# Attention softmax sums: even and odd heads interleaved by partition, with numerators and denominators gathered by DMA instead of masked adds

A Trainium2 kernel in raw Bass, reviewed for correctness before it was run.

## The reference

~~~python
import numpy as np
import jax
import jax.numpy as jnp
def _softmax(x, axis=-1):
    return jax.nn.softmax(x, axis=axis)
def _gelu(x):
    return jax.nn.gelu(x, approximate=True)
def _silu(x):
    return jax.nn.silu(x)
def _sigmoid(x):
    return jax.nn.sigmoid(x)
def _layernorm(x, axis=-1, eps=1e-05):
    m = jnp.mean(x, axis=axis, keepdims=True)
    v = jnp.var(x, axis=axis, keepdims=True)
    return (x - m) / jnp.sqrt(v + eps)
def _scatter_add(tgt, idx, src, axis=0):
    return tgt.at[idx].add(src)
def _segment_sum(src, seg, n):
    return jax.ops.segment_sum(src, seg, n)
kernel_name = 'mk_macaron_d1_jaxref_r8_a55335'
def setup_inputs(seed: int=0):
    np.random.seed(seed)
    _w = jnp.asarray
    def _L0_attn_setup():
        import math
        import jax, jax.numpy as jnp
        import numpy as np
        NUM_HEADS = 32
        HIDDEN = 512
        HEAD_DIM = HIDDEN // NUM_HEADS
        NEG_INF = -1e+30
        def _alibi_slopes(n: int) -> jnp.ndarray:
            cp2 = 2 ** math.floor(math.log2(n))
            base = 2.0 ** (-2.0 ** (-(math.log2(cp2) - 3)))
            slopes = base ** np.arange(1, cp2 + 1, dtype=np.float64)
            if cp2 != n:
                extra_base = 2.0 ** (-2.0 ** (-(math.log2(2 * cp2) - 3)))
                rem = min(cp2, n - cp2)
                extra = extra_base ** np.arange(1, 1 + 2 * rem, 2, dtype=np.float64)
                slopes = np.concatenate([slopes, extra])
            return jnp.asarray(slopes, dtype=jnp.float32)
        key = jax.random.key(seed)
        k1, k2, k3 = jax.random.split(key, 3)
        B, S = (2, 256)
        hidden_states = jax.random.normal(k1, (B, S, HIDDEN), dtype=jnp.float32)
        Wqkv = jax.random.normal(k2, (HIDDEN, NUM_HEADS * HEAD_DIM + 2 * HEAD_DIM), dtype=jnp.float32) * 0.02
        Wo = jax.random.normal(k3, (HIDDEN, HIDDEN), dtype=jnp.float32) * 0.02
        return {'hidden_states': hidden_states, 'Wqkv': Wqkv, 'Wo': Wo}
    _L0_attn_in = _L0_attn_setup()
    def _L0_ffn_setup():
        import jax, jax.numpy as jnp
        import numpy as np
        HIDDEN = 512
        INTER = 1376
        GROUP = 128
        B, S = (4, 256)
        NIB = jnp.uint32(15)
        def _pack_rows(nib):
            r = nib.reshape(-1, 8, nib.shape[-1])
            shifts = (jnp.arange(8, dtype=jnp.uint32) * 4)[None, :, None]
            return jnp.sum(r << shifts, axis=1, dtype=jnp.uint32)
        def _pack_cols(nib):
            r = nib.reshape(nib.shape[0], -1, 8)
            shifts = (jnp.arange(8, dtype=jnp.uint32) * 4)[None, None, :]
            return jnp.sum(r << shifts, axis=2, dtype=jnp.uint32)
        def _dequant(qw, qz, sc, g_idx):
            shifts = jnp.arange(8, dtype=jnp.uint32) * 4
            wq = qw[:, None, :] >> shifts[None, :, None] & NIB
            wq = wq.reshape(-1, qw.shape[1]).astype(jnp.float32)
            zq = qz[:, :, None] >> shifts[None, None, :] & NIB
            zq = zq.reshape(qz.shape[0], -1).astype(jnp.float32) + 1.0
            return sc[g_idx] * (wq - zq[g_idx])
        key = jax.random.key(seed)
        ks = jax.random.split(key, 7)
        n_groups = HIDDEN // GROUP
        n_groups_d = INTER // GROUP
        x = jax.random.normal(ks[0], (B, S, HIDDEN), jnp.float32)
        nib_w_gu = jax.random.randint(ks[1], (HIDDEN, 2 * INTER), 0, 16).astype(jnp.uint32)
        nib_z_gu = jax.random.randint(ks[2], (n_groups, 2 * INTER), 0, 15).astype(jnp.uint32)
        qweight_gu = _pack_rows(nib_w_gu)
        qzeros_gu = _pack_cols(nib_z_gu)
        scales_gu = jax.random.uniform(ks[3], (n_groups, 2 * INTER), jnp.float32, 0.005, 0.02)
        g_idx_gu = jnp.arange(HIDDEN, dtype=jnp.int32) // GROUP
        nib_w_d = jax.random.randint(ks[4], (INTER, HIDDEN), 0, 16).astype(jnp.uint32)
        nib_z_d = jax.random.randint(ks[5], (n_groups_d, HIDDEN), 0, 15).astype(jnp.uint32)
        qweight_down = _pack_rows(nib_w_d)
        qzeros_down = _pack_cols(nib_z_d)
        scales_down = jax.random.uniform(ks[6], (n_groups_d, HIDDEN), jnp.float32, 0.005, 0.02)
        g_idx_down = jnp.arange(INTER, dtype=jnp.int32) // GROUP
        return {'x': x, 'qweight_gu': qweight_gu, 'qzeros_gu': qzeros_gu, 'scales_gu': scales_gu, 'g_idx_gu': g_idx_gu, 'qweight_down': qweight_down, 'qzeros_down': qzeros_down, 'scales_down': scales_down, 'g_idx_down': g_idx_down}
    _L0_ffn_in = _L0_ffn_setup()
    _d = {'L0_attn_hidden_states': _L0_attn_in['hidden_states'], 'L0_attn_Wqkv': _L0_attn_in['Wqkv'], 'L0_attn_Wo': _L0_attn_in['Wo'], 'L0_ffn_qweight_gu': _L0_ffn_in['qweight_gu'], 'L0_ffn_qzeros_gu': _L0_ffn_in['qzeros_gu'], 'L0_ffn_scales_gu': _L0_ffn_in['scales_gu'], 'L0_ffn_g_idx_gu': _L0_ffn_in['g_idx_gu'], 'L0_ffn_qweight_down': _L0_ffn_in['qweight_down'], 'L0_ffn_qzeros_down': _L0_ffn_in['qzeros_down'], 'L0_ffn_scales_down': _L0_ffn_in['scales_down'], 'L0_ffn_g_idx_down': _L0_ffn_in['g_idx_down']}
    _x0 = _d['L0_attn_hidden_states']
    _d['L0_attn_hidden_states'] = jax.random.normal(jax.random.fold_in(jax.random.key(seed), 1), (4, 256, 512), dtype=_x0.dtype)
    del _x0
    return _d
def reference(L0_attn_hidden_states, L0_attn_Wqkv, L0_attn_Wo, L0_ffn_qweight_gu, L0_ffn_qzeros_gu, L0_ffn_scales_gu, L0_ffn_g_idx_gu, L0_ffn_qweight_down, L0_ffn_qzeros_down, L0_ffn_scales_down, L0_ffn_g_idx_down):
    def _L0_attn_ref(hidden_states, Wqkv, Wo):
        import math
        import jax, jax.numpy as jnp
        import numpy as np
        NUM_HEADS = 32
        HIDDEN = 512
        HEAD_DIM = HIDDEN // NUM_HEADS
        NEG_INF = -1e+30
        def _alibi_slopes(n: int) -> jnp.ndarray:
            cp2 = 2 ** math.floor(math.log2(n))
            base = 2.0 ** (-2.0 ** (-(math.log2(cp2) - 3)))
            slopes = base ** np.arange(1, cp2 + 1, dtype=np.float64)
            if cp2 != n:
                extra_base = 2.0 ** (-2.0 ** (-(math.log2(2 * cp2) - 3)))
                rem = min(cp2, n - cp2)
                extra = extra_base ** np.arange(1, 1 + 2 * rem, 2, dtype=np.float64)
                slopes = np.concatenate([slopes, extra])
            return jnp.asarray(slopes, dtype=jnp.float32)
        B, S, H = hidden_states.shape
        nH, d = (NUM_HEADS, HEAD_DIM)
        scale = d ** (-0.5)
        qkv = hidden_states @ Wqkv
        q = qkv[..., :nH * d].reshape(B, S, nH, d)
        k = qkv[..., nH * d:nH * d + d]
        v = qkv[..., nH * d + d:]
        scores = jnp.einsum('bqhd,bkd->bhqk', q, k) * scale
        pos_q = jnp.arange(S)[:, None]
        pos_k = jnp.arange(S)[None, :]
        slopes = _alibi_slopes(nH)
        alibi = slopes[:, None, None] * (pos_k - pos_q).astype(jnp.float32)
        causal = pos_k <= pos_q
        scores = jnp.where(causal[None, None], scores + alibi[None], NEG_INF)
        probs = jax.nn.softmax(scores, axis=-1)
        attn = jnp.einsum('bhqk,bkd->bqhd', probs, v).reshape(B, S, H)
        return attn @ Wo
    def _L0_ffn_ref(x, qweight_gu, qzeros_gu, scales_gu, g_idx_gu, qweight_down, qzeros_down, scales_down, g_idx_down):
        import jax, jax.numpy as jnp
        import numpy as np
        HIDDEN = 512
        INTER = 1376
        GROUP = 128
        B, S = (4, 256)
        NIB = jnp.uint32(15)
        def _pack_rows(nib):
            r = nib.reshape(-1, 8, nib.shape[-1])
            shifts = (jnp.arange(8, dtype=jnp.uint32) * 4)[None, :, None]
            return jnp.sum(r << shifts, axis=1, dtype=jnp.uint32)
        def _pack_cols(nib):
            r = nib.reshape(nib.shape[0], -1, 8)
            shifts = (jnp.arange(8, dtype=jnp.uint32) * 4)[None, None, :]
            return jnp.sum(r << shifts, axis=2, dtype=jnp.uint32)
        def _dequant(qw, qz, sc, g_idx):
            shifts = jnp.arange(8, dtype=jnp.uint32) * 4
            wq = qw[:, None, :] >> shifts[None, :, None] & NIB
            wq = wq.reshape(-1, qw.shape[1]).astype(jnp.float32)
            zq = qz[:, :, None] >> shifts[None, None, :] & NIB
            zq = zq.reshape(qz.shape[0], -1).astype(jnp.float32) + 1.0
            return sc[g_idx] * (wq - zq[g_idx])
        w_gu = _dequant(qweight_gu, qzeros_gu, scales_gu, g_idx_gu)
        inter = jnp.einsum('bsh,hf->bsf', x, w_gu)
        gate, up = (inter[..., :INTER], inter[..., INTER:])
        h = jax.nn.silu(gate) * up
        w_d = _dequant(qweight_down, qzeros_down, scales_down, g_idx_down)
        return jnp.einsum('bsf,fh->bsh', h, w_d)
    x = L0_attn_hidden_states
    x = x + 0.5 * _L0_ffn_ref(_layernorm(x, axis=-1), L0_ffn_qweight_gu, L0_ffn_qzeros_gu, L0_ffn_scales_gu, L0_ffn_g_idx_gu, L0_ffn_qweight_down, L0_ffn_qzeros_down, L0_ffn_scales_down, L0_ffn_g_idx_down)
    x = x + _L0_attn_ref(_layernorm(x, axis=-1), L0_attn_Wqkv, L0_attn_Wo)
    x = x + 0.5 * _L0_ffn_ref(_layernorm(x, axis=-1), L0_ffn_qweight_gu, L0_ffn_qzeros_gu, L0_ffn_scales_gu, L0_ffn_g_idx_gu, L0_ffn_qweight_down, L0_ffn_qzeros_down, L0_ffn_scales_down, L0_ffn_g_idx_down)
    return x
_drawn_inputs = setup_inputs
def setup_inputs(seed=0):
    import zlib
    import numpy as np
    out = dict(_drawn_inputs(seed))
    spreads = {}
    factors = {}
    for name, (base, spread) in spreads.items():
        noise = np.random.default_rng([zlib.crc32(name.encode()), seed]).standard_normal(out[name].shape)
        drawn = base * np.exp(spread * noise) if base else spread * noise
        out[name] = jnp.asarray(drawn.astype(out[name].dtype))
    for name, factor in factors.items():
        out[name] = (out[name] * factor).astype(out[name].dtype)
    return out
~~~

## The kernel before

This version passed the check below.

Parts that the change does not touch are left out, as marked.

~~~python
from contextlib import ExitStack
import numpy as np
import concourse.bass as bass
from concourse import mybir
F32 = mybir.dt.float32
F32R = mybir.dt.float32r
I32 = mybir.dt.int32
U8 = mybir.dt.uint8
BF16 = mybir.dt.bfloat16
ALU = mybir.AluOpType
ACT = mybir.ActivationFunctionType
AX_X = mybir.AxisListType.X
P = 128
EPS = 1e-5
STEP = 32
def alibi_slopes(n):
    cp2 = 2 ** int(np.floor(np.log2(n)))
    base = 2.0 ** (-2.0 ** (-(np.log2(cp2) - 3)))
    return [float(np.float32(v)) for v in base ** np.arange(1, n + 1, dtype=np.float64)]
class Steps:
    def __init__(self, eng, sem, base=0):
        self.eng, self.sem, self.base, self.n = eng, sem, base, 0
# ... lines 23 to 27 left out
def macaron_block(nc, x_in, w_qkv, w_o, qw_gu, qz_gu, sc_gu, gi_gu, qw_d, qz_d, sc_d, gi_d, out):
    B, S, D = x_in.shape
    T = B * S
    HD = (w_qkv.shape[1] - D) // 2
    NH = D // HD
    F = qw_d.shape[0] * 8
    G_GU, G_D = sc_gu.shape[0], sc_d.shape[0]
    TT = T // P
    KT = D // P
    NJ = (F + P - 1) // P
    HALF = 4 * P
    NHALF = T // HALF
    SEC = (0, 3, 7, NJ)
    SECW = (SEC[1] * P, (SEC[2] - SEC[1]) * P, F - SEC[2] * P)
    NO = NH // 8
    NU = 3 * NO
    NS = NH // 2
    KP_J = SEC[1]
    ROWS1 = list(range(SEC[1], NJ)) + list(range(SEC[1]))
    SLOPES = alibi_slopes(NH)
    WPR = F // 8
# ... lines 49 to 53 left out
    spill = [None] + [nc.dram_tensor(f"gate_up_part{n}", (P, 2 * KT * 2 * SECW[n]), F32, kind="Internal").ap()
                      for n in (1, 2)]
    spill_d = nc.dram_tensor("down_part", (P, 2 * 2 * D), F32, kind="Internal").ap()
    s_rows = [nc.dram_tensor(f"scale_rows{n}", (G_GU, 2 * w), F32, kind="Internal").ap()
              for n, w in enumerate(SECW)]
    z_rows = [nc.dram_tensor(f"zero_rows{n}", (G_GU, 2 * w // 4), F32, kind="Internal").ap()
              for n, w in enumerate(SECW)]
    q_rows = nc.dram_tensor("q_rows", (B, 2, P, KT * S), F32, kind="Internal").ap()
    slope_rows = nc.dram_tensor("slope_rows", (2, HD, NS * S), F32, kind="Internal").ap()
    d_rows = nc.dram_tensor("down_rows", (G_D, D + D // 4), F32, kind="Internal").ap()
# ... lines 64 to 79 left out
    causal = place("causal", [P, P], BF16, 2)
    pid = place("pid", [P, 4], I32, 4)
    pmask = place("pmask", [P, 8], F32, 4)
    kmask = place("kmask", [P, 2], F32, 4)
    slope = place("slope", [P, 2, NS], F32, 4)
# ... lines 85 to 99 left out
    zs = [place(f"zs{n}", [P, KT, 2, w], U8, 1) for n, w in enumerate(SECW)]
    at[0] = max(at[0], dq_at + 4 * (KT * (D + 9 * HD) + KT * D + KT * S))
    ff_at = at[0] = (at[0] + 255) // 256 * 256
    sil = place("sil", [P, 2, HALF], F32, 4)
# ... lines 104 to 115 left out
    at[0] = dq_at
    wqkv = place("wqkv", [P, KT, D + 9 * HD], F32, 4)
    wo = place("wo", [P, KT, D], F32, 4)
    xa = place("xa", [P, KT, S], F32, 4)
    assert at[0] <= ff_at
    at[0] = ff_at
    pt_b = place("pt_b", [P, 4, 2, S], F32, 4)
    at_t = place("at_t", [P, 2, KT, S], F32, 4)
    assert at[0] <= tail_at
    qp_a = place("qp_a", [P, NS, S], F32R, 4)
    qst = place("qst", [P, 2, KT, S], F32R, 4)
    steps = place("steps", [P, S], F32R, 4)
    kconst = place("kconst", [P, S], F32, 4)
    vp = place("vp", [P, 3, 2, 2, 2 * HD], F32, 4)
    nm = place("nm", [P, 2, NH], F32, 4)
    two = place("two", [P, 2, S], F32R, 4)
    far_at = tail_at + 2 * KT * 2 * SECW[1] * 4
    assert at[0] <= far_at
    at[0] = far_at
    qp_b = place("qp_b", [P, NS, S], F32R, 4)
    pt_a = place("pt_a", [P, 4, 2, S], F32, 4)
    pt_far = place("pt_far", [P, 4, 2, P], F32, 4)
    num = place("num", [P, S], F32, 4)
    den = place("den", [P, S], F32, 4)
    assert at[0] <= top, (at[0], top)
    at[0] = wd_at + KP_J * 2 * D * 4
    kp = place("kp", [P, 3, 2, S], F32R, 4)
    assert at[0] <= wd_at + (KP_J + 2) * 2 * D * 4
    at[0] = xt_at
# ... lines 145 to 149 left out
    with ctx:
        bank = [ctx.enter_context(nc.psum_tensor(f"bank{n}", [P, 512], F32)) for n in range(6)]
        wide = ctx.enter_context(nc.psum_tensor("bank6_7", [P, 1024], F32))
# ... lines 153 to 155 left out
        def sem(name):
            return ctx.enter_context(nc.semaphore(name))
# ... lines 158 to 165 left out
        raw_d_in = [sem(f"raw_down_loaded{n}") for n in range(2)]
        aw_in = sem("attn_weights_loaded")
        consts = sem("consts_ready")
        pool_step = sem("pool_step")
# ... lines 170 to 223 left out
        q_in = [sem(f"q_rows_placed{b}") for b in range(B)]
        a_s = sem("scores_done")
        a_max = sem("max_ready")
        a_mt = sem("max_transposed")
        a_mhi = sem("max_hi_ready")
        a_mlo = sem("max_lo_ready")
        m_in = [sem(f"max_rows_placed{b}") for b in range(B)]
        a_st = sem("shifted_scores_t_done")
        a_exp = sem("exp_done")
        a_sel = sem("exp_masked")
        a_near = sem("first_keys_times_v")
        a_pv = sem("all_keys_times_v")
        a_even = sem("even_heads_taken")
        a_odd = sem("odd_heads_added")
        a_norm = sem("attn_normed")
        a_y = sem("attn_projected")
        a_x = sem("attn_x_updated")
        stored = sem("out_stored")
        block = ctx.enter_context(nc.Block())
        def tile_no(kind, s, t):
            return {"ffn": 4 * s + t + (8 if s >= 2 else 0), "attn": 8 + 2 * s + t}[kind]
        def jt(s, p):
            return ROWS1[p] if s == 1 else p
        def score_units(b, n):
            first = 2 + n if b == 1 else 4 * n // 3
            count = 1 + (n == 8) if b == 1 else 1 + (n % 3 == 2)
# ... lines 250 to 256 left out
        def out_bank(b, t):
            return bank[6 + t] if b == B - 1 else (bank[1 - t] if b == 0 else bank[t])
        def sums_bank(g):
            return bank[2 + g % 2]
        def normed(b):
# ... lines 262 to 278 left out
        def _(sp):
            def load_raw(j):
                if j >= 3:
                    sp.wait_ge(gu_w, j - 2)
                for e in range(2):
                    src = bass.AP(qw_gu.tensor, j * P, [[2 * F, D // 8], [F, 2], [1, jw(j)]])
                    dst = raw[64 * e:64 * e + 64, j % 3, 0:2 * jw(j)].rearrange("p (g n) -> p g n", g=2)
                    sp.dma_start(dst, src).then_inc(raw_in[j % 3], 16)
            def load_raw_d(j):
                if j >= 2:
                    sp.wait_ge(d_w, j - 1)
                src = bass.AP(qw_d.tensor, j * (P // 8) * D, [[D, jw(j) // 8], [0, 8], [1, D]])
                sp.dma_start(raw_d[0:jw(j), j % 2, :], src).then_inc(raw_d_in[j % 2], 16)
            for t in range(4):
                sp.dma_start(x[:, t, :], x_tiles[t]).then_inc(x_in_s[t], 16)
# ... lines 294 to 313 left out
                        sp.dma_start(x[:, t, :], x_tiles[t]).then_inc(x_in_s[4], 16)
            sp.wait_ge(d_lo, NJ)
            sp.wait_ge(gu_lo, NJ)
            qkv_rows = w_qkv.rearrange("(k p) n -> p k n", p=P)
            sp.dma_start(wqkv[:, :, 0:D], qkv_rows[:, :, 0:D]).then_inc(aw_in, 16)
            sp.dma_start(wqkv[:, :, D + 8 * HD:D + 9 * HD], qkv_rows[:, :, D + HD:D + 2 * HD])\
                .then_inc(aw_in, 16)
            for c in (0, 2, 3, 4, 6, 7):
                cols = slice(D + c * HD, D + (c + 1) * HD)
                sp.dma_start(wqkv[:, :, cols], qkv_rows[:, :, D:D + HD]).then_inc(aw_in, 16)
            wo_rows = w_o.rearrange("(m o r) n -> m r o n", m=4, o=NO)
            for m in range(4):
                sp.dma_start(wo[32 * m:32 * m + 32, :, :], wo_rows[m]).then_inc(aw_in, 16)
            for n in (1, 2):
                part = w_sec[n][:, :, :, :, :].bitcast(F32).rearrange("p a k g n -> p (a k g n)")
                sp.dma_start(spill[n], part).then_inc(spilled, 16)
            d_part = w_d[:, KP_J:KP_J + 2, :, :].bitcast(F32).rearrange("p j a n -> p (j a n)")
            sp.dma_start(spill_d, d_part).then_inc(d_spilled, 16)
            sp.wait_ge(spilled, 32)
            sp.wait_ge(slopes_wide, 1)
            sp.wait_ge(steps_ok, 1)
            for s in range(2):
                for r, part, rows in ((0, 64 * s, 1), (1, 64 * s + 32, 1), (2, 1, 2), (12, 12, 4)):
                    sp.dma_start(slope_rows[s, r:r + rows], qp_a[part:part + rows, :, :].bitcast(F32)
                                 .rearrange("o h q -> o (h q)")).then_inc(slopes_out, 16)
# ... lines 339 to 342 left out
            def constant_rows(b):
                dst = qp[b][:, :, :].bitcast(F32).rearrange("p h q -> p (h q)")
                for s in range(2):
                    sp.dma_start(dst[64 * s + 16:64 * s + 32, :], slope_rows[s]).then_inc(q_in[b], 16)
            def q_to_dram(b, h):
                sp.wait_ge(a_qhi, 2 * b + h + 1)
# ... lines 349 to 353 left out
            def q_to_rows(b, h):
                sp.wait_ge(q_out[b], 64 if b == 1 else 32 * (h + 1))
                dst = qp[b][:, :, :].bitcast(F32).rearrange("p (o m) q -> p o (m q)", o=NO)
                for s in range(2):
                    for row0, part in ((0, 0), (32, 1), (48, 0)):
                        src = bass.AP(q_rows.tensor, ((2 * b + part) * P + HD * s) * KT * S + 2 * h * S,
                                      [[KT * S, HD], [2 * HD * KT * S, NO], [1, 2 * S]])
                        rows = dst[64 * s + row0:64 * s + row0 + HD, :, 2 * h * S:2 * (h + 1) * S]
                        sp.dma_start(rows, src).then_inc(q_in[b], 16)
            constant_rows(0)
            for h in range(2):
# ... lines 365 to 383 left out
            sp.dma_start(d_part, spill_d).then_inc(d_refilled, 16)
            sp.wait_ge(a_pv, NO * B)
            sp.wait_ge(a_norm, NO * B)
            for j in range(SEC[1], NJ):
                n, cols = section(j)
# ... lines 389 to 399 left out
        def _(pool):
# ... lines 401 to 413 left out
            def groups(cols, count):
# ... lines 415 to 419 left out
                st.did(nc.gpsimd.tensor_scalar(g, g, float(count - 1), 0.0, ALU.min, ALU.max))
            def group_of(col):
                return bass.IndirectOffsetOnAxis(ap=gidx[:, col:col + 1], axis=0)
            def gather_scales(n, kt):
# ... lines 424 to 428 left out
            def gather_down(j):
                row = bass.IndirectOffsetOnAxis(ap=gidx[0:jw(j), KT + j:KT + j + 1], axis=0)
                dst = w_d[0:jw(j), j, :, :].rearrange("p a n -> p (a n)")[:, 0:D + D // 4].bitcast(F32)
                nc.gpsimd.indirect_dma_start(dst, None, d_rows, row).then_inc(d_gathered[j], 16)
            pool.wait_ge(gi_sel, 2)
            groups(slice(0, KT), G_GU)
# ... lines 435 to 465 left out
            for c in (1, 5):
                nc.gpsimd.memset(wqkv[:, :, D + c * HD:D + (c + 1) * HD], 0.0).then_inc(w_zeros, 1)
            pool.wait_ge(spilled, 32)
            pool.wait_ge(d_spilled, 16)
# ... lines 470 to 495 left out
            st.wait()
            nc.gpsimd.tensor_tensor(kconst[:, :], kconst[:, :], far, ALU.add).then_inc(k_base, 1)
            pool.wait_ge(k_base, 1)
            nc.gpsimd.memset(vp[:, :, :, :, :], 1.0).then_inc(v_ones, 1)
            for b in range(B):
                for n in range(NU):
# ... lines 502 to 511 left out
        def _(act):
            gu3 = sc_gu.rearrange("r (g n) -> r g n", g=2)
            def scale_rows(n, cols, src):
                act.dma_start(s_rows[n].rearrange("r (g n) -> r g n", g=2)[:, :, cols], gu3[:, :, src])\
                    .then_inc(s_ok[n], 16)
# ... lines 517 to 533 left out
            def xt_high(s, t):
                act.wait_ge(tr_ok, tile_no("ffn", s, t) + 1)
                src = tr_bank(s, t)[:, :].rearrange("p (k n) -> p k n", k=KT)
                nc.scalar.copy(xt[:, 0, :, t * P:(t + 1) * P], src).then_inc(xt_hi, 1)
            def gu_high(j):
                act.wait_ge(gu_w, j + 1)
                nc.scalar.copy(gu_weights(0, j), gu_product(j)).then_inc(gu_hi, 1)
            def d_high(j):
                act.wait_ge(d_w, j + 1)
                nc.scalar.copy(d_weights(0, j), wf[0:jw(j), j % 2, :]).then_inc(d_hi, 1)
            def silu(s, p):
                n = NJ * s + p
# ... lines 546 to 554 left out
            def h_high(s, p):
                n = NJ * s + p
                act.wait_ge(h_ok, n + 1)
                if n >= 2:
                    act.wait_ge(down_ok, n - 1)
                nc.scalar.copy(hs[0:jw(jt(s, p)), n % 2, 0, :], hf[0:jw(jt(s, p)), n % 2, :]).then_inc(h_hi, 1)
            def x_copy(b, t):
                act.wait_ge(tr_ok, tile_no("attn", b, t) + 1)
                nc.scalar.copy(xa[:, :, t * P:(t + 1) * P],
                               ln_bank(b, t)[:, :].rearrange("p (k n) -> p k n", k=KT)).then_inc(a_xt, 1)
            def k_high(b):
# ... lines 566 to 568 left out
                else:
                    act.wait_ge(a_kp, 2 * b)
                nc.scalar.copy(two[:, 0, :], kv_bank(b)[:, 0:S]).then_inc(a_khi, 1)
            def q_high(b, h):
                act.wait_ge(a_q, 2 * b + h + 1)
                if b >= 1 and h == 0:
                    act.wait_ge(q_out[b - 1], 64)
                src = q_bank(b, h)[:, :].rearrange("p (m q) -> p m q", m=2)
                nc.scalar.activation(qst[:, 0, 2 * h:2 * h + 2, :], src, ACT.Copy, scale=HD ** -0.5)\
                    .then_inc(a_qhi, 1)
            def max_high(b):
                act.wait_ge(a_mt, b + 1)
                act.wait_ge(a_kp, 2 * min(b + 2, B))
                nc.scalar.copy(two[0:NH, 0, :], bank[6][0:NH, 0:S]).then_inc(a_mhi, 1)
            def max_to_rows(b):
                act.wait_ge(a_mhi, b + 1)
                act.wait_ge(a_mlo, b + 1)
                act.wait_ge(q_in[b], 16 * 14)
                for s in range(2):
                    for r in range(2):
                        act.dma_start(qp[b][64 * s + 18 + r:64 * s + 19 + r, :, :].bitcast(F32),
                                      two[s:NH:2, r, :].bitcast(F32)).then_inc(m_in[b], 16)
            def exps(b, n):
                o, u = divmod(n, 3)
                g, e = NO * b + o, NU * b + n
                if u < 2 and g >= 2:
                    act.wait_ge(a_near, g - 1)
                if u == 2 and g >= 1:
                    act.wait_ge(a_pv, g)
                for s in range(2):
                    act.wait_ge(a_st, 2 * e + s + 1)
                    dst = pt[o % 2][:, 2 * u:2 * u + 2, s, :] if u < 2 else pt_far[:, :, s, :]
                    src = bank[4 + s][:, :].rearrange("p (h q) -> p h q", h=2 if u < 2 else 4)
                    nc.scalar.activation(dst, src, ACT.Exp).then_inc(a_exp, 1)
            def even_heads(g):
                act.wait_ge(a_pv, g + 1)
                if g >= 1:
                    act.wait_ge(a_norm, g)
                for dst, m in ((num, 4), (den, 5)):
                    nc.scalar.activation(dst[:, :], sums_bank(g)[:, 0:S], ACT.Copy, scale=pmask[:, m:m + 1])\
                        .then_inc(a_even, 1)
            for t in range(4):
                xt_high(0, t)
            act.wait_ge(z_unpacked[1], 8)
            nc.scalar.copy(z8[0:2 * G_GU, SECW[0]:F], zi[0:2 * G_GU, SECW[0]:F]).then_inc(z_bytes[1], 1)
            act.wait_ge(z_unpacked[2], 8)
            nc.scalar.copy(z8[32:32 + G_D, 0:D], zi[32:32 + G_D, 0:D]).then_inc(z_bytes[2], 1)
            gu_high(0)
            gu_high(1)
            for j in range(NJ):
                silu(0, j)
                if j + 2 < NJ:
                    gu_high(j + 2)
# ... lines 622 to 664 left out
                    k_high(b + 2)
                if n == 9 and b + 1 < B:
                    max_high(b + 1)
                if n == 10 and b + 1 < B:
                    max_to_rows(b + 1)
                if b == B - 1 and n in (8, 10):
                    act.wait_ge(a_st, 2 * NU * (B - 1))
                    for t in range(2):
                        xt_high(2, n - 8 + t)
            act.wait_ge(up_ok, 2 * NJ)
            for b in range(B):
                for n in range(NU):
                    exps(b, n)
                    g = NO * b + n // 3 - 1
                    if n % 3 == 2 and g >= 0:
                        even_heads(g)
                    between(b, n)
            nc.scalar.activation(hot[:, 0:1], hot[:, 1:2], ACT.Silu)
            silu(2, 0)
            even_heads(NO * B - 1)
            h_high(2, 0)
            for j in range(1, NJ):
                silu(2, j)
                h_high(2, j)
            for t in range(4):
                xt_high(3, t)
            for j in range(NJ):
                silu(3, j)
                h_high(3, j)
        @block.vector
        def _(dve):
            st = Steps(dve, dve_step)
            def moments(tiles):
                for t in tiles:
# ... lines 699 to 702 left out
            def rstd_seed(half):
                a, u, y = nwt[:, 0, :], nwt[:, 1, :], rstd[:, 4 * half:4 * half + 4]
                st.wait()
                st.did(nc.vector.tensor_scalar(a, mv[:, 4 * half:4 * half + 4, 1], EPS, None, ALU.add))
                st.wait()
                st.did(nc.vector.tensor_scalar(u.bitcast(I32), a.bitcast(I32), 1, None,
                                               ALU.logical_shift_right))
                st.wait()
                st.did(nc.vector.tensor_scalar(y.bitcast(I32), u.bitcast(I32), -1.0, float(0x5f3759df),
                                               ALU.mult, ALU.add))
                st.did(nc.vector.tensor_scalar(a, a, -0.5, None, ALU.mult))
            def rstd_step(half):
                a, u, y = nwt[:, 0, :], nwt[:, 1, :], rstd[:, 4 * half:4 * half + 4]
                st.wait()
                st.did(nc.vector.tensor_tensor(u, y, y, ALU.mult))
                st.wait()
                st.did(nc.vector.tensor_tensor(u, u, a, ALU.mult))
                st.wait()
                st.did(nc.vector.scalar_tensor_tensor(out=y, in0=u, scalar=1.5, in1=y, op0=ALU.add,
                                                      op1=ALU.mult))
            def rstds(half):
                rstd_seed(half)
# ... lines 725 to 727 left out
            def xn_tile(n, tile, spread=False):
                if n >= 2:
                    dve.wait_ge(tr_ok, n - 1)
                dst, src = xn[:, n % 2, :], x[:, tile, :]
                if spread:
                    dst = dst.rearrange("p (k e r) -> p k e r", k=KT, e=2)
                    src = src.rearrange("p (r k e) -> p k e r", k=KT, e=2)
                nc.vector.tensor_scalar(dst, src, mv[:, tile, 0:1],
                                        rstd[:, tile:tile + 1], ALU.subtract, ALU.mult).then_inc(xn_ok, 1)
            def xt_low(s, t):
                dve.wait_ge(xt_hi, 4 * s + t + 1)
                src = tr_bank(s, t)[:, :].rearrange("p (k n) -> p k n", k=KT)
                nc.vector.tensor_tensor(xt[:, 1, :, t * P:(t + 1) * P], src,
                                        xt[:, 0, :, t * P:(t + 1) * P].bitcast(F32), ALU.subtract)\
                    .then_inc(xt_lo, 1)
            def ffn_xn(s, t):
                xn_tile(tile_no("ffn", s, t), 4 * (s % 2) + t, spread=True)
            def gu_weight(j):
# ... lines 746 to 758 left out
                st.wait()
                nc.vector.tensor_tensor(w, w, gu_weights(0, j).bitcast(F32), ALU.mult).then_inc(gu_w, 1)
            def gu_low(j):
                dve.wait_ge(gu_hi, j + 1)
                nc.vector.tensor_tensor(gu_weights(1, j), gu_product(j), gu_weights(0, j).bitcast(F32),
                                        ALU.subtract).then_inc(gu_lo, 1)
            def d_weight(j):
# ... lines 766 to 776 left out
                st.wait()
                nc.vector.tensor_tensor(w, w, d_weights(0, j).bitcast(F32), ALU.mult).then_inc(d_w, 1)
            def d_low(j):
                dve.wait_ge(d_hi, j + 1)
                nc.vector.tensor_tensor(d_weights(1, j), wf[0:jw(j), j % 2, :], d_weights(0, j).bitcast(F32),
                                        ALU.subtract).then_inc(d_lo, 1)
            def h_mul(s, p):
# ... lines 784 to 788 left out
                nc.vector.tensor_tensor(hf[0:jw(jt(s, p)), n % 2, :], sil[0:jw(jt(s, p)), n % 2, :],
                                        up_ps[0:jw(jt(s, p)), :], ALU.mult).then_inc(h_ok, 1)
            def h_low(s, p):
                n = NJ * s + p
# ... lines 793 to 796 left out
            def ffn_out(s, tiles=range(4)):
                for t in tiles:
                    dve.wait_ge(*((sum_ok, 3 * s + t + 1) if t < 3 else (down_ok, NJ * (s + 1))))
                    r = x[:, 4 * (s % 2) + t, :]
                    nc.vector.scalar_tensor_tensor(out=r, in0=acc[t][:, :], scalar=0.5, in1=r,
                                                   op0=ALU.mult, op1=ALU.add).then_inc(x_upd, 1)
            dve.wait_ge(pool_step, 1)
            st.did(nc.vector.tensor_scalar(shifts[:, 0:1], pid[:, 0:1], 64, 4, ALU.bitwise_and,
# ... lines 805 to 869 left out
                    st.wait()
                    ffn_xn(1, 0)
                    ffn_xn(1, 1)
            for t in range(2, 4):
                xt_low(1, t)
            ffn_out(0)
            def partition_masks():
                block, pair = pid[:, 1:2], pid[:, 2:3]
                st.did(nc.vector.tensor_scalar(block, pid[:, 0:1], 63, 4, ALU.bitwise_and,
                                               ALU.logical_shift_right))
                st.did(nc.vector.tensor_scalar(pair, pid[:, 0:1], 63, 1, ALU.bitwise_and,
                                               ALU.logical_shift_right))
                st.did(nc.vector.tensor_scalar(pid[:, 3:4], pid[:, 0:1], 31, 4, ALU.bitwise_and,
                                               ALU.logical_shift_right))
                st.wait()
                st.did(nc.vector.tensor_copy(pmask[:, 6:7], block))
                st.did(nc.vector.tensor_copy(pmask[:, 7:8], pair))
                st.did(nc.vector.tensor_copy(pmask[:, 5:6], pid[:, 3:4]))
                st.wait()
                for col, src, value in ((0, 6, 0.0), (1, 6, 3.0), (2, 7, 8.0), (3, 7, 9.0), (4, 5, 0.0)):
                    st.did(nc.vector.tensor_scalar(pmask[:, col:col + 1], pmask[:, src:src + 1], value, None,
                                                   ALU.is_equal))
                st.did(nc.vector.tensor_scalar(pmask[:, 6:7], pmask[:, 6:7], 2.0, None, ALU.is_equal))
                st.wait()
                st.did(nc.vector.tensor_tensor(pmask[:, 0:1], pmask[:, 0:1], pmask[:, 6:7], ALU.add))
                st.wait()
                nc.vector.tensor_tensor(pmask[:, 0:1], pmask[:, 0:1], pmask[:, 1:2], ALU.subtract)\
                    .then_inc(masks_ok, 1)
            def key_steps():
                row, thr, far = pid[:, 1:2], kmask[:, 0:1], kmask[:, 1:2]
                st.did(nc.vector.tensor_scalar(row, pid[:, 0:1], 63, 0, ALU.bitwise_and, ALU.logical_shift_right))
                st.wait()
                st.did(nc.vector.tensor_copy(thr, row))
                st.wait()
                st.did(nc.vector.tensor_scalar(far, thr, 20.0, -1e30, ALU.is_ge, ALU.mult))
                st.did(nc.vector.tensor_scalar(pmask[:, 7:8], thr, 28.0, None, ALU.is_lt))
                st.wait()
                nc.vector.tensor_tensor(far, far, pmask[:, 7:8], ALU.mult).then_inc(masks_ok, 1)
                nc.vector.tensor_scalar(thr, thr, -19.0 - P / STEP, float(STEP), ALU.add, ALU.mult)\
                    .then_inc(masks_ok, 1)
            def slope_table():
# ... lines 911 to 947 left out
            def q_low(b, h):
                dve.wait_ge(a_qhi, 2 * b + h + 1)
                src = q_bank(b, h)[:, :].rearrange("p (m q) -> p m q", m=2)
                nc.vector.scalar_tensor_tensor(out=qst[:, 1, 2 * h:2 * h + 2, :], in0=src, scalar=HD ** -0.5,
                                               in1=qst[:, 0, 2 * h:2 * h + 2, :].bitcast(F32),
                                               op0=ALU.mult, op1=ALU.subtract).then_inc(a_qlo, 1)
            def k_low(b):
                if b == 0:
                    dve.wait_ge(k_gaps, 2)
                    dve.wait_ge(k_base, 1)
                    dve.wait_ge(v_ones, 1)
                if b == 3:
                    dve.wait_ge(a_st, 2 * NU)
                    dve.wait_ge(a_pv, NO)
                if b == 2:
                    dve.wait_ge(slopes_out, 16 * 10)
                dve.wait_ge(a_khi, b + 1)
                rest = two[:, 1, :].bitcast(F32)
                src = kv_bank(b)
                st.did(nc.vector.scalar_tensor_tensor(out=rest, in0=src[:, 0:S], scalar=pmask[:, 1:2],
                                                      in1=kconst[:, :], op0=ALU.mult, op1=ALU.add))
                for u in range(2):
                    nc.vector.tensor_copy(vp[:, b % 3, :, u, u * HD:(u + 1) * HD],
                                          src[:, S:S + 2 * HD].rearrange("p (t d) -> p t d", t=2))\
                        .then_inc(a_vp, 1)
                st.wait()
                for u in range(2):
                    rows = slice(64 * u, 64 * u + 64)
                    nc.vector.scalar_tensor_tensor(out=kp[rows, b % 3, u, :], in0=two[rows, 0, :].bitcast(F32),
                                                   scalar=pmask[rows, 0:1], in1=rest[rows, :],
                                                   op0=ALU.mult, op1=ALU.add).then_inc(a_kp, 1)
            def odd_heads(g):
                dve.wait_ge(a_even, 2 * g + 2)
                for dst, m in ((num, 5), (den, 4)):
                    nc.vector.scalar_tensor_tensor(out=dst[:, :], in0=sums_bank(g)[:, S:2 * S],
                                                   scalar=pmask[:, m:m + 1], in1=dst[:, :],
                                                   op0=ALU.mult, op1=ALU.add).then_inc(a_odd, 1)
            def normalise(g):
                b, o = divmod(g, NO)
                dve.wait_ge(a_odd, 2 * g + 2)
                st.did(nc.vector.stream_shuffle(den[:, :], den[:, :], [(r + HD) % (2 * HD) for r in range(2 * HD)]))
                st.wait()
                st.did(nc.vector.reciprocal(den[:, :], den[:, :]))
                st.wait()
                if b >= 2:
                    dve.wait_ge(a_y, 2 * (b - 1))
                nc.vector.tensor_tensor(normed(b)[:, o, :], num[:, :], den[:, :], ALU.mult).then_inc(a_norm, 1)
            def attn_out(b, t):
                dve.wait_ge(a_y, 2 * b + t + 1)
                r = x[:, 2 * b + t, :]
                nc.vector.tensor_tensor(r, r, out_bank(b, t)[:, :], ALU.add).then_inc(a_x, 1)
            for j in range(NJ):
                def units(slot):
                    k = 3 * (j - 6) + slot - 2
# ... lines 1002 to 1078 left out
                        ffn_xn(2, 3)
                    if n in (8, 10):
                        for t in range(2):
                            xt_low(2, n - 8 + t)
                if n == 9 and b + 1 < B:
                    max_low(b + 1)
            for b in range(B):
                for n in range(NU):
                    units = score_units(b + 1, n)
                    for k in units[0:1]:
                        maxima(b + 1, k)
                    g = NO * b + n // 3
                    if n % 3 == 2 and g >= 1:
                        odd_heads(g - 1)
                    if n % 3 == 0 and g >= 2:
                        normalise(g - 2)
                    for k in units[1:2]:
                        maxima(b + 1, k)
                    between(b, n)
            normalise(NO * B - 2)
            odd_heads(NO * B - 1)
            h_mul(2, 0)
            h_low(2, 0)
            normalise(NO * B - 1)
            h_mul(2, 1)
            h_low(2, 1)
            attn_out(B - 1, 0)
            attn_out(B - 1, 1)
            for j in range(2, NJ):
                h_mul(2, j)
                h_low(2, j)
                if j == NJ - 4:
                    dve.wait_ge(a_x, TT)
# ... lines 1112 to 1126 left out
        def _(pe):
# ... lines 1128 to 1139 left out
            PARTS = ((0, 0), (1, 0), (0, 1))
# ... lines 1141 to 1160 left out
            def down(s, p):
# ... lines 1162 to 1171 left out
                if s == 2 and p == 0:
                    pe.wait_ge(a_norm, NO * B)
                    pe.wait_ge(xt_lo, 12)
                for t in range(4):
# ... lines 1176 to 1251 left out
                    if u < 2:
                        w, q = kp[:, b % 3, s, 0:P], qp[b][:, 4 * o + 2 * u:4 * o + 2 * u + 2, :]
                    else:
                        w, q = kp[:, b % 3, s, P:S], qp[b][:, 4 * o:4 * o + 4, P:S]
                    nc.tensor.matmul(bank[4 + s][:, :].rearrange("p (h q) -> p h q", h=heads), w, q, start=True, stop=True)\
                        .then_inc(a_st, 1)
            def near_values(g):
                b, o = divmod(g, NO)
                pe.wait_ge(a_sel, 3 * g + 2)
                if g == 0:
                    pe.wait_ge(x_upd, 8)
                if g >= 2:
                    pe.wait_ge(a_odd, 2 * g - 2)
                for u in range(2):
                    for i in range(4):
                        ins = nc.tensor.matmul(sums_bank(g)[32 * i:32 * i + 32, u * S:(u + 1) * S],
                                               vp[:, b % 3, 0, u, :], pt[o % 2][:, i, u, :],
                                               start=(u == 0), stop=False, skip_group_check=True)
                ins.then_inc(a_near, 1)
            def far_values(g):
                b, o = divmod(g, NO)
                pe.wait_ge(a_sel, 3 * g + 3)
                for u in range(2):
                    for i in range(4):
                        ins = nc.tensor.matmul(sums_bank(g)[32 * i:32 * i + 32, u * S + P:(u + 1) * S],
                                               vp[:, b % 3, 1, u, :], pt_far[:, i, u, :],
                                               start=False, stop=True, skip_group_check=True)
                ins.then_inc(a_pv, 1)
            def project_out(b, t, steps):
                pe.wait_ge(a_norm, NO * b + steps[-1] + 1)
                for k in steps:
                    ins = nc.tensor.matmul(out_bank(b, t)[:, :], normed(b)[:, k, t * P:(t + 1) * P],
                                           wo[:, k, :], start=(k == 0), stop=(k == KT - 1))
                if steps[-1] == KT - 1:
                    ins.then_inc(a_y, 1)
# ... lines 1287 to 1335 left out
            down(0, NJ - 1)
            for j in range(NJ):
                def unit(slot):
                    k = 3 * (j - 6) + slot - 2
                    if 0 <= k < NU:
                        scores(0, k)
                gate_up(1, j, 0)
                if j == 2:
                    pe.wait_ge(xt_lo, 8)
                    for t in range(2):
                        transposes(tile_no("attn", 0, t), ln_bank(0, t))
                if j == 3:
                    pe.wait_ge(aw_in, 16 * 12)
                    pe.wait_ge(w_zeros, 2)
                    project_q(0, 0)
                    project_q(0, 1)
                if j == 4:
                    project_kv(0)
                    pe.wait_ge(a_qlo, 2)
                    transposes(tile_no("attn", 1, 0), ln_bank(1, 0))
                if j == 5:
                    project_q(1, 0)
                if j == 6:
                    project_kv(1)
                unit(0)
# ... lines 1361 to 1376 left out
            for b in range(B):
                for n in range(NU):
                    shifted_scores(b, n)
                    units = score_units(b + 1, n)
                    for k in units[0:1]:
                        scores(b + 1, k)
                    g = NO * b + n // 3
                    if n % 3 == 1 and g >= 1:
                        near_values(g - 1)
                        far_values(g - 1)
                    between(b, n)
                    for k in units[1:2]:
                        scores(b + 1, k)
            near_values(NO * B - 1)
            gate_up(2, 0, 0)
            far_values(NO * B - 1)
            gate_up(2, 0, 1)
            gate_up(2, 1, 0)
# ... lines 1395 to 1416 left out
_INS = ["L0_attn_hidden_states", "L0_attn_Wqkv", "L0_attn_Wo", "L0_ffn_qweight_gu", "L0_ffn_qzeros_gu",
        "L0_ffn_scales_gu", "L0_ffn_g_idx_gu", "L0_ffn_qweight_down", "L0_ffn_qzeros_down",
        "L0_ffn_scales_down", "L0_ffn_g_idx_down"]
def kernel(**inputs):
# ... lines 1421 to 1424 left out
    for name in _INS:
# ... lines 1426 to 1429 left out
        args.append(nc.dram_tensor(f"in_{name}", a.shape, mybir.dt.from_np(a.dtype), kind="ExternalInput").ap())
    shape = inputs["L0_attn_hidden_states"].shape
    out = nc.dram_tensor("out", shape, F32, kind="ExternalOutput").ap()
# ... lines 1433 to 1436 left out
~~~

## The change

The V operand now puts V and the ones in alternate columns, so each PSUM sums bank holds numerators and denominators on alternate partitions. One ScalarE copy moves the whole bank to a new SBUF tile `sums`. Four strided DMAs then place the matching rows in `num` and `den`. This replaces four masked ScalarE and VectorE passes and the VectorE shuffle, and `Wo` is loaded with its rows interleaved in the same order.

~~~diff
--- before.py
+++ after.py
@@ -128,8 +128,9 @@
     kconst = place("kconst", [P, S], F32, 4)
     vp = place("vp", [P, 3, 2, 2, 2 * HD], F32, 4)
     nm = place("nm", [P, 2, NH], F32, 4)
     two = place("two", [P, 2, S], F32R, 4)
+    sums = place("sums", [P, 2, S], F32, 4)
     far_at = tail_at + 2 * KT * 2 * SECW[1] * 4
     assert at[0] <= far_at
     at[0] = far_at
     qp_b = place("qp_b", [P, NS, S], F32R, 4)
@@ -232,10 +233,10 @@
         a_exp = sem("exp_done")
         a_sel = sem("exp_masked")
         a_near = sem("first_keys_times_v")
         a_pv = sem("all_keys_times_v")
-        a_even = sem("even_heads_taken")
-        a_odd = sem("odd_heads_added")
+        a_sums = sem("sums_copied")
+        n_in = sem("sums_placed")
         a_norm = sem("attn_normed")
         a_y = sem("attn_projected")
         a_x = sem("attn_x_updated")
         stored = sem("out_stored")
@@ -322,9 +323,11 @@
                 cols = slice(D + c * HD, D + (c + 1) * HD)
                 sp.dma_start(wqkv[:, :, cols], qkv_rows[:, :, D:D + HD]).then_inc(aw_in, 16)
             wo_rows = w_o.rearrange("(m o r) n -> m r o n", m=4, o=NO)
             for m in range(4):
-                sp.dma_start(wo[32 * m:32 * m + 32, :, :], wo_rows[m]).then_inc(aw_in, 16)
+                for s in range(2):
+                    sp.dma_start(wo[32 * m + s:32 * m + 32:2, :, :], wo_rows[m, s * HD:(s + 1) * HD])\
+                        .then_inc(aw_in, 16)
             for n in (1, 2):
                 part = w_sec[n][:, :, :, :, :].bitcast(F32).rearrange("p a k g n -> p (a k g n)")
                 sp.dma_start(spill[n], part).then_inc(spilled, 16)
             d_part = w_d[:, KP_J:KP_J + 2, :, :].bitcast(F32).rearrange("p j a n -> p (j a n)")
@@ -599,15 +602,21 @@
                     act.wait_ge(a_st, 2 * e + s + 1)
                     dst = pt[o % 2][:, 2 * u:2 * u + 2, s, :] if u < 2 else pt_far[:, :, s, :]
                     src = bank[4 + s][:, :].rearrange("p (h q) -> p h q", h=2 if u < 2 else 4)
                     nc.scalar.activation(dst, src, ACT.Exp).then_inc(a_exp, 1)
-            def even_heads(g):
+            def copy_sums(g):
                 act.wait_ge(a_pv, g + 1)
                 if g >= 1:
+                    act.wait_ge(n_in, 64 * g)
+                nc.scalar.copy(sums[:, :, :], sums_bank(g)[:, :].rearrange("p (u q) -> p u q", u=2))\
+                    .then_inc(a_sums, 1)
+            def place_sums(g):
+                act.wait_ge(a_sums, g + 1)
+                if g >= 1:
                     act.wait_ge(a_norm, g)
-                for dst, m in ((num, 4), (den, 5)):
-                    nc.scalar.activation(dst[:, :], sums_bank(g)[:, 0:S], ACT.Copy, scale=pmask[:, m:m + 1])\
-                        .then_inc(a_even, 1)
+                for u in range(2):
+                    act.dma_start(den[u:P:2, :], sums[1 - u:P:2, u, :]).then_inc(n_in, 16)
+                    act.dma_start(num[u:P:2, :], sums[u:P:2, u, :]).then_inc(n_in, 16)
             for t in range(4):
                 xt_high(0, t)
             act.wait_ge(z_unpacked[1], 8)
             nc.scalar.copy(z8[0:2 * G_GU, SECW[0]:F], zi[0:2 * G_GU, SECW[0]:F]).then_inc(z_bytes[1], 1)
@@ -673,17 +682,20 @@
                         xt_high(2, n - 8 + t)
             act.wait_ge(up_ok, 2 * NJ)
             for b in range(B):
                 for n in range(NU):
-                    exps(b, n)
                     g = NO * b + n // 3 - 1
                     if n % 3 == 2 and g >= 0:
-                        even_heads(g)
+                        copy_sums(g)
+                    exps(b, n)
+                    if n % 3 == 2 and g >= 0:
+                        place_sums(g)
                     between(b, n)
             nc.scalar.activation(hot[:, 0:1], hot[:, 1:2], ACT.Silu)
             silu(2, 0)
-            even_heads(NO * B - 1)
+            copy_sums(NO * B - 1)
             h_high(2, 0)
+            place_sums(NO * B - 1)
             for j in range(1, NJ):
                 silu(2, j)
                 h_high(2, j)
             for t in range(4):
@@ -878,16 +890,13 @@
                 st.did(nc.vector.tensor_scalar(block, pid[:, 0:1], 63, 4, ALU.bitwise_and,
                                                ALU.logical_shift_right))
                 st.did(nc.vector.tensor_scalar(pair, pid[:, 0:1], 63, 1, ALU.bitwise_and,
                                                ALU.logical_shift_right))
-                st.did(nc.vector.tensor_scalar(pid[:, 3:4], pid[:, 0:1], 31, 4, ALU.bitwise_and,
-                                               ALU.logical_shift_right))
                 st.wait()
                 st.did(nc.vector.tensor_copy(pmask[:, 6:7], block))
                 st.did(nc.vector.tensor_copy(pmask[:, 7:8], pair))
-                st.did(nc.vector.tensor_copy(pmask[:, 5:6], pid[:, 3:4]))
-                st.wait()
-                for col, src, value in ((0, 6, 0.0), (1, 6, 3.0), (2, 7, 8.0), (3, 7, 9.0), (4, 5, 0.0)):
+                st.wait()
+                for col, src, value in ((0, 6, 0.0), (1, 6, 3.0), (2, 7, 8.0), (3, 7, 9.0)):
                     st.did(nc.vector.tensor_scalar(pmask[:, col:col + 1], pmask[:, src:src + 1], value, None,
                                                    ALU.is_equal))
                 st.did(nc.vector.tensor_scalar(pmask[:, 6:7], pmask[:, 6:7], 2.0, None, ALU.is_equal))
                 st.wait()
@@ -966,28 +975,20 @@
                 src = kv_bank(b)
                 st.did(nc.vector.scalar_tensor_tensor(out=rest, in0=src[:, 0:S], scalar=pmask[:, 1:2],
                                                       in1=kconst[:, :], op0=ALU.mult, op1=ALU.add))
                 for u in range(2):
-                    nc.vector.tensor_copy(vp[:, b % 3, :, u, u * HD:(u + 1) * HD],
+                    nc.vector.tensor_copy(vp[:, b % 3, :, u, u:2 * HD:2],
                                           src[:, S:S + 2 * HD].rearrange("p (t d) -> p t d", t=2))\
                         .then_inc(a_vp, 1)
                 st.wait()
                 for u in range(2):
                     rows = slice(64 * u, 64 * u + 64)
                     nc.vector.scalar_tensor_tensor(out=kp[rows, b % 3, u, :], in0=two[rows, 0, :].bitcast(F32),
                                                    scalar=pmask[rows, 0:1], in1=rest[rows, :],
                                                    op0=ALU.mult, op1=ALU.add).then_inc(a_kp, 1)
-            def odd_heads(g):
-                dve.wait_ge(a_even, 2 * g + 2)
-                for dst, m in ((num, 5), (den, 4)):
-                    nc.vector.scalar_tensor_tensor(out=dst[:, :], in0=sums_bank(g)[:, S:2 * S],
-                                                   scalar=pmask[:, m:m + 1], in1=dst[:, :],
-                                                   op0=ALU.mult, op1=ALU.add).then_inc(a_odd, 1)
             def normalise(g):
                 b, o = divmod(g, NO)
-                dve.wait_ge(a_odd, 2 * g + 2)
-                st.did(nc.vector.stream_shuffle(den[:, :], den[:, :], [(r + HD) % (2 * HD) for r in range(2 * HD)]))
-                st.wait()
+                dve.wait_ge(n_in, 64 * (g + 1))
                 st.did(nc.vector.reciprocal(den[:, :], den[:, :]))
                 st.wait()
                 if b >= 2:
                     dve.wait_ge(a_y, 2 * (b - 1))
@@ -1087,17 +1088,14 @@
                     units = score_units(b + 1, n)
                     for k in units[0:1]:
                         maxima(b + 1, k)
                     g = NO * b + n // 3
-                    if n % 3 == 2 and g >= 1:
-                        odd_heads(g - 1)
-                    if n % 3 == 0 and g >= 2:
+                    if n % 3 == 1 and g >= 2:
                         normalise(g - 2)
                     for k in units[1:2]:
                         maxima(b + 1, k)
                     between(b, n)
             normalise(NO * B - 2)
-            odd_heads(NO * B - 1)
             h_mul(2, 0)
             h_low(2, 0)
             normalise(NO * B - 1)
             h_mul(2, 1)
@@ -1260,9 +1258,9 @@
                 pe.wait_ge(a_sel, 3 * g + 2)
                 if g == 0:
                     pe.wait_ge(x_upd, 8)
                 if g >= 2:
-                    pe.wait_ge(a_odd, 2 * g - 2)
+                    pe.wait_ge(a_sums, g - 1)
                 for u in range(2):
                     for i in range(4):
                         ins = nc.tensor.matmul(sums_bank(g)[32 * i:32 * i + 32, u * S:(u + 1) * S],
                                                vp[:, b % 3, 0, u, :], pt[o % 2][:, i, u, :],
@@ -1344,9 +1342,9 @@
                     pe.wait_ge(xt_lo, 8)
                     for t in range(2):
                         transposes(tile_no("attn", 0, t), ln_bank(0, t))
                 if j == 3:
-                    pe.wait_ge(aw_in, 16 * 12)
+                    pe.wait_ge(aw_in, 16 * 16)
                     pe.wait_ge(w_zeros, 2)
                     project_q(0, 0)
                     project_q(0, 1)
                 if j == 4:
~~~

## The check

The check is the build for the chip, then a run in the instruction-level simulator with its race detector on. The run must end, and the outputs must be finite and agree with the reference within bounds. The ways it can end:

A. it passes
B. a data race: two accesses to the same memory (SBUF, PSUM or DRAM) that nothing orders, a PSUM bank conflict among them
C. a semaphore race: a wait that different increments can meet, or an increment or clear that is not ordered with a wait and can change what the wait sees
D. deadlock or hang: instructions wait on each other for ever, whether the build finds the cycle, the simulator stops, or the run times out
E. NaN or inf turns up in an output or on the way
F. wrong values: finite, but they differ from the reference by more than the check allows
G. a read of memory that was never written or still holds another tile's data, or an access out of bounds
H. the build refuses the kernel: no space, an operand or instruction that the hardware rules do not allow, or a check of the builder such as low-precision accumulation
I. the chip stops the program with an error

## The review, before the run

**Layout.** `vp[:, b % 3, :, u, u:2 * HD:2]` puts V[d] in column 2d+u and leaves ones at parity 1-u.
- Block u of the bank therefore has numerators on rows 32i+2d+u and denominators on the other parity.
- `num[u:P:2]` takes `sums[u:P:2, u]` and `den[u:P:2]` takes `sums[1 - u:P:2, u]`. Both parities are written, so all 128 rows are defined.
- `wo[32 * m + s:32 * m + 32:2]` takes `wo_rows[m, s * HD:(s + 1) * HD]`, so row 32m+2d+s holds old row 16s+d. This matches `num`, and the head order over m and o is unchanged.

**Space.** The tail window is 2·4·2·512·4 = 32768 bytes. The older tiles take 16384+8192+1024+1024+1536+256+2048 = 30464. `sums` adds 2048, giving 32512, so `assert at[0] <= far_at` holds.

**Aliasing of `sums` with `w_sec[1]`.**
- ACT first writes it after `up_ok, 2 * NJ` and `a_pv`. The spill is ordered before that through Pool, DVE and PE.
- SP refills only after `a_norm, NO * B`, which follows `n_in` 1024, so the last DMA read has ended.

**PSUM banks 2 and 3.** `near_values(g)` waits `a_sums, g - 1`, which is `copy_sums(g-2)` on the same bank. DVE no longer reads the sums from these banks. `down(2,0)` waits `a_norm` 16, which implies copy 15. The start flags are untouched.

**Semaphore counts.**
- `aw_in` now gets 2+6+8 = 16 DMAs, and the wait is `16 * 16`.
- `n_in` gets 4·16 = 64 per group. `copy_sums(g)` waits `64 * g` before overwriting `sums`, and `normalise(g)` waits `64 * (g + 1)`.
- Group g+1 cannot issue until `copy_sums(g+1)` has seen every increment of group g, so no two groups mix on `n_in`. The Trainium skill's DMA page says only the full count of 16 per DMA proves that data has landed, and these waits use full totals.

**`num` and `den` reuse.** `place_sums(g)` waits `a_norm, g`, so `normalise(g-1)` has finished reading. The in-place reciprocal follows `n_in`, and its result is fenced by `st.wait()`.

**Deadlock, steady state.** Call the current group G.
- ACT at (G,2) runs `copy_sums(G-1)`, which needs `a_pv` G. `exps` already required that value at this point.
- `place_sums(G-1)` needs `normalise(G-2)`, now on DVE at (G,1). That needs `place_sums(G-2)`, issued on ACT at (G-1,2). The order is strictly backward.
- The `normalise` calls cover 0..13 in the loop, then 14 and 15.

**Deadlock, tail.** ACT runs `silu`, `copy_sums(15)`, `h_high(2,0)`, `place_sums(15)`. DVE runs `normalise(14)`, `h_mul`, `h_low`, `normalise(15)`. Each wait is met by an earlier step.

**Least trusted place.** `normalise` slid from n%3==0 to n%3==1. `project_out(b-1)`, called from the PE's unseen `between`, waits `a_norm` 4b, which now arrives at DVE n=4 instead of n=3.
- If PE projected at n=3 with b=1 or 2, it would withhold `scores` for n=4. DVE needs those for the `maxima` call that precedes `normalise`, so the engines would hang.
- At n=4 or later it is safe, because PE issues `scores` before `between`.
- The swapped `bank[1 - t]` for batch 0 suggests that the projection follows several other uses of banks 0 and 1, which points to a later n.

**Lost ordering.** PE no longer hears from DVE through `a_odd`. The waits on score maxima and on `a_norm` should give newer knowledge of DVE. Otherwise only `normalise` waited on `a_odd`, and it now waits on `n_in`.

**Removed masks.** `pmask` columns 4 and 5 and `pid` column 3 have no other visible reader.

**Strided DMAs.** Step 2 lies in dim 0, which the Trainium skill's SBUF page gives as the place partitions come from. `max_to_rows` already reads `two[s:NH:2, ...]` this way. The concurrent writes to `num`, `den` and `wo` are on disjoint partitions.

**Numerics.** The sums and the reciprocal are the same as before, and the copies are fp32.

Chances: A 0.77, B 0.05, C 0.02, D 0.08, E 0.01, F 0.02, G 0.02, H 0.02, I 0.01.
Forecast: A

## The result

The version passed the check. It also gave the right result on a Trainium2 chip.

## Why

**Layout.** Three edits have to agree, and they do.
- `vp[:, b % 3, :, u, u:2 * HD:2]` puts V[d] in column 2d+u. The other columns keep the ones of Pool's `memset(vp[:, :, :, :, :], 1.0)`. A later batch that reuses a slot writes the same columns, so the ones survive.
- In block u of the bank, row 32i+2d+u is a numerator and row 32i+2d+1-u holds the denominator. `num[u:P:2]` takes `sums[u:P:2, u, :]`, and `den[u:P:2]` takes `sums[1 - u:P:2, u, :]`. Element d of each slice meets element d of the other, and u = 0 and 1 together fill all 128 rows.
- The result row is 32m+2d+s, and `wo[32 * m + s:32 * m + 32:2, :, :]` loads old row 16s+d there. With the same number of loads but the old row order, the projection would pair rows with the wrong weights and give finite wrong values (not run).

**Life of `sums`.** ACT writes it in `copy_sums(g)`, and four DMAs read it. The next copy waits `n_in, 64 * g`, which is 4 DMAs of 16 for each of g groups. No DMA of group g is issued before that copy, so no later increment can fill the count. A wait at `16 * g` could pass with reads still in flight (not run).

**Life of `num` and `den`.** `place_sums(g)` waits `a_norm, g`, so `normalise(g-1)` has finished with both tiles. `normalise(g)` waits `64 * (g + 1)`, so all four DMAs have landed before the in-place reciprocal.

**PSUM banks 2 and 3.** `sums_bank` alternates. `near_values(g)` waits `a_sums, g - 1`, which covers the copies of groups 0 to g-2. The last of these is the previous user of the same bank. Since `copy_sums` takes both halves in one instruction and DVE no longer reads the sums from the bank, one increment per group covers the hand-over from group to group.

**Order of the engines.** Take group G.
- In ACT's code, `copy_sums(G-1)` and `place_sums(G-1)` stand at n%3 = 2 of G.
- In DVE's code, `normalise(G-2)` stands at n%3 = 1 of G. In PE's code, `far_values(G-1)` stands at n%3 = 1 of G.
- `place_sums(G-1)` waits for that `normalise`, which waits for `place_sums(G-2)`, one group earlier in ACT's code. Each of these waits points back.
- At the end ACT has `silu(2, 0)`, `copy_sums(15)`, `h_high(2, 0)`, `place_sums(15)`. DVE has `normalise(14)`, `h_mul(2, 0)`, `h_low(2, 0)`, `normalise(15)`. `normalise(14)` needs `place_sums(14)`, issued at n = 11 of the last batch, and `a_y` at 4, from projections of earlier batches. In the printed lines neither list blocks the other.

**Weights and space.** `aw_in` now receives 2 + 6 + 8 = 16 DMAs, and PE waits `16 * 16`. With the old `16 * 12`, PE could start before every load had landed (not run). With `sums` the tiles from `qp_a` on take 32512 bytes, within the 32768 from `tail_at` to `far_at`.

**Not settled.** No run with a part left out is shown. The trip at which PE calls `project_out` stands in lines left out. The pass shows only that the later `normalise` did not make it hang. What replaces any ordering that PE used to get from `a_odd`, beyond the bank hand-over, is likewise not visible; the race detector reported nothing.

## On a chip

On the chip a DMA's engines finish independently and only the full semaphore count shows that the data has landed, as the Trainium skill's page on DMA bandwidth and descriptors states. The version did give the right result on a Trainium2 chip. Nothing shown says how its speed there compares with the version before.

## The review in hindsight

The forecast of a pass was right. The deciding step was the count on the new semaphore: "Group g+1 cannot issue until `copy_sums(g+1)` has seen every increment of group g, so no two groups mix on `n_in`." Together with the trace of `place_sums` and `normalise` ("The order is strictly backward"), this closed two of the new hazards, reuse of `sums` and a cycle between ACT and DVE.

There is one real flaw. Two places were passed on likelihood. For the projection the review worked out which trip would hang and which would not, then relied on what `bank[1 - t]` "suggests"; the trip itself is in lines left out. For the lost `a_odd` wait it wrote that other waits "should give newer knowledge" without naming one line that does so for a particular buffer. The run showed no hang and no race at either.

## What to carry to other kernels

When masked arithmetic is replaced by strided DMAs, follow one element through every renamed row: the producer's columns, the gather's source and destination slices, and the consumer's weight rows must change together. Give each DMA batch a full-count wait before its source is rewritten and another before its destination is read, and where, as here, the next batch reuses the semaphore and the destination, check that it cannot issue until the first has been counted and the last reader of that destination has finished. When a load is split into more DMAs, recount the consumer's wait; when a step moves to a later trip, place every engine's calls in code order again and check that each wait points back.
